# Column-sum buffer for the node degrees: its placement in SBUF and the ordering of its updates over the counting rounds

A Trainium2 kernel in raw Bass, reviewed for correctness before it was run.

## The reference

~~~python
import numpy as np
import jax
import jax.numpy as jnp
def _softmax(x, axis=-1):
    return jax.nn.softmax(x, axis=axis)
def _gelu(x):
    return jax.nn.gelu(x, approximate=True)
def _silu(x):
    return jax.nn.silu(x)
def _sigmoid(x):
    return jax.nn.sigmoid(x)
def _layernorm(x, axis=-1, eps=1e-05):
    m = jnp.mean(x, axis=axis, keepdims=True)
    v = jnp.var(x, axis=axis, keepdims=True)
    return (x - m) / jnp.sqrt(v + eps)
def _scatter_add(tgt, idx, src, axis=0):
    return tgt.at[idx].add(src)
def _segment_sum(src, seg, n):
    return jax.ops.segment_sum(src, seg, n)
kernel_name = 'mk_gps_d1_gnn_r8_0f00c7'
def setup_inputs(seed: int=0):
    np.random.seed(seed)
    _w = jnp.asarray
    def _rec_inputs():
        import jax
        import jax.numpy as jnp
        _gk = jax.random.key(seed)
        x = -8.776e-05 + 1 * jax.random.normal(jax.random.fold_in(_gk, 1), (1250, 512), jnp.float32)
        src = jax.random.randint(jax.random.fold_in(_gk, 2), (20000,), 0, 1250, jnp.int32)
        dst = jnp.minimum((1250 * jax.random.uniform(jax.random.fold_in(_gk, 3), (20000,)) ** 2.0).astype(jnp.int32), 9999)
        _o = jnp.argsort(dst, stable=True)
        src = src[_o]
        dst = dst[_o]
        return (x, src, dst)
    x, src, dst = _rec_inputs()
    def _L0_gnn_setup():
        import jax, jax.numpy as jnp
        import numpy as np
        N_NODES = 1250
        N_EDGES = 20000
        D_IN = 512
        D_OUT = 512
        key = jax.random.key(seed)
        k1, k2, k3 = jax.random.split(key, 3)
        x = jax.random.normal(k1, (N_NODES, D_IN), dtype=jnp.float32)
        W = jax.random.normal(k2, (D_IN, D_OUT), dtype=jnp.float32) * (1.0 / np.sqrt(D_IN))
        b = jnp.zeros((D_OUT,), dtype=jnp.float32)
        edge_index = jax.random.randint(k3, (2, N_EDGES), 0, N_NODES, dtype=jnp.int32)
        return {'x': x, 'W': W, 'b': b, 'edge_index': edge_index}
    _L0_gnn_all = _L0_gnn_setup()
    _L0_gnn_in = {k: v for k, v in _L0_gnn_all.items() if k in ('W', 'b')}
    del _L0_gnn_all
    def _L0_mix_setup():
        import jax, jax.numpy as jnp
        import numpy as np
        DIM = 512
        HEADS = 8
        HEAD_DIM = DIM // HEADS
        key = jax.random.key(seed)
        ks = jax.random.split(key, 9)
        B, T, C = (8, 1024, DIM)
        s = 1.0 / np.sqrt(C)
        x = jax.random.normal(ks[0], (B, T, C), dtype=jnp.float32)
        Wq = jax.random.uniform(ks[1], (C, C), jnp.float32, -s, s)
        bq = jax.random.uniform(ks[2], (C,), jnp.float32, -s, s)
        Wk = jax.random.uniform(ks[3], (C, C), jnp.float32, -s, s)
        bk = jax.random.uniform(ks[4], (C,), jnp.float32, -s, s)
        Wv = jax.random.uniform(ks[5], (C, C), jnp.float32, -s, s)
        bv = jax.random.uniform(ks[6], (C,), jnp.float32, -s, s)
        Wo = jax.random.uniform(ks[7], (C, C), jnp.float32, -s, s)
        bo = jax.random.uniform(ks[8], (C,), jnp.float32, -s, s)
        return {'x': x, 'Wq': Wq, 'bq': bq, 'Wk': Wk, 'bk': bk, 'Wv': Wv, 'bv': bv, 'Wo': Wo, 'bo': bo}
    _L0_mix_all = _L0_mix_setup()
    _L0_mix_in = {k: v for k, v in _L0_mix_all.items() if k in ('Wq', 'bq', 'Wk', 'bk', 'Wv', 'bv', 'Wo', 'bo')}
    del _L0_mix_all
    def _L0_ffn_setup():
        import jax, jax.numpy as jnp
        import numpy as np
        E, TOPK, H, DK, DV, D = (4, 2, 8, 64, 64, 512)
        B, L = (4, 1024)
        VDIM = H * DV
        def _silu(x):
            return x * jax.nn.sigmoid(x)
        def _l2norm(x):
            return x * jax.lax.rsqrt(jnp.sum(x * x, axis=-1, keepdims=True) + 1e-06)
        def _forward(h, Wq, Wgate, Wk, Wv, Wb, Wa, A_log, dt_bias, Wg, o_norm_weight, Wo):
            Bs, Ls, _ = h.shape
            scores = jax.nn.softmax((h @ Wgate).astype(jnp.float32), axis=-1)
            rw, sel = jax.lax.top_k(scores, TOPK)
            rw = rw / jnp.sum(rw, axis=-1, keepdims=True)
            bi = jnp.arange(Bs)[:, None, None]
            li = jnp.arange(Ls)[None, :, None]
            w_full = jnp.zeros((Bs, Ls, E), jnp.float32).at[bi, li, sel].set(rw)
            m = jnp.transpose(w_full > 0, (2, 0, 1))
            q = _l2norm(_silu(h @ Wq).reshape(Bs, Ls, H, DK))
            k = _l2norm(_silu(h @ Wk).reshape(Bs, Ls, H, DK))
            v = _silu(h @ Wv).reshape(Bs, Ls, H, DV)
            beta = jax.nn.sigmoid(h @ Wb)
            g = -jnp.exp(A_log) * jax.nn.softplus((h @ Wa).astype(jnp.float32) + dt_bias)
            beta_e = beta[None] * m[..., None]
            g_e = jnp.where(m[..., None], g[None], 0.0)
            scale = DK ** (-0.5)
            xs = (jnp.moveaxis(q, 1, 0), jnp.moveaxis(k, 1, 0), jnp.moveaxis(v, 1, 0), jnp.moveaxis(beta_e, 2, 0), jnp.moveaxis(g_e, 2, 0))
            def step(S, x):
                qt, kt, vt, bt, gt = x
                S = S * jnp.exp(gt)[..., None, None]
                kv = jnp.einsum('bhk,ebhkv->ebhv', kt, S)
                delta = (vt[None] - kv) * bt[..., None]
                S = S + kt[None, :, :, :, None] * delta[..., None, :]
                ot = jnp.einsum('bhk,ebhkv->ebhv', qt * scale, S)
                return (S, ot)
            S0 = jnp.zeros((E, Bs, H, DK, DV), jnp.float32)
            _, o = jax.lax.scan(step, S0, xs)
            o = jnp.moveaxis(o, 0, 2)
            core = jnp.einsum('ble,eblhv->blhv', w_full, o)
            gate = _silu((h @ Wg).reshape(Bs, Ls, H, DV))
            core = core * jax.lax.rsqrt(jnp.mean(core * core, axis=-1, keepdims=True) + 1e-05)
            core = core * o_norm_weight * gate
            return core.reshape(Bs, Ls, VDIM) @ Wo
        key = jax.random.key(seed)
        ks = jax.random.split(key, 12)
        std = 0.02
        h = jax.random.normal(ks[0], (B, L, D), jnp.float32)
        Wq = jax.random.normal(ks[1], (D, H * DK), jnp.float32) * std
        Wgate = jax.random.normal(ks[2], (D, E), jnp.float32) * std
        Wk = jax.random.normal(ks[3], (D, H * DK), jnp.float32) * std
        Wv = jax.random.normal(ks[4], (D, VDIM), jnp.float32) * std
        Wb = jax.random.normal(ks[5], (D, H), jnp.float32) * std
        Wa = jax.random.normal(ks[6], (D, H), jnp.float32) * std
        Wg = jax.random.normal(ks[7], (D, VDIM), jnp.float32) * std
        Wo = jax.random.normal(ks[8], (VDIM, D), jnp.float32) * std
        A = jax.random.uniform(ks[9], (H,), jnp.float32, 0.0001, 16.0)
        A_log = jnp.log(A)
        dt = jnp.exp(jax.random.uniform(ks[10], (H,), jnp.float32) * (np.float32(np.log(0.1)) - np.float32(np.log(0.001))) + np.float32(np.log(0.001)))
        dt = jnp.maximum(dt, 0.0001)
        dt_bias = dt + jnp.log(-jnp.expm1(-dt))
        o_norm_weight = jnp.ones((DV,), jnp.float32)
        return {'hidden_states': h, 'Wq': Wq, 'Wgate': Wgate, 'Wk': Wk, 'Wv': Wv, 'Wb': Wb, 'Wa': Wa, 'A_log': A_log, 'dt_bias': dt_bias, 'Wg': Wg, 'o_norm_weight': o_norm_weight, 'Wo': Wo}
    _L0_ffn_all = _L0_ffn_setup()
    _L0_ffn_in = {k: v for k, v in _L0_ffn_all.items() if k in ('Wq', 'Wgate', 'Wk', 'Wv', 'Wb', 'Wa', 'A_log', 'dt_bias', 'Wg', 'o_norm_weight', 'Wo')}
    del _L0_ffn_all
    return {'x': x, 'src': src, 'dst': dst, 'L0_gnn_W': _L0_gnn_in['W'], 'L0_gnn_b': _L0_gnn_in['b'], 'L0_mix_Wq': _L0_mix_in['Wq'], 'L0_mix_bq': _L0_mix_in['bq'], 'L0_mix_Wk': _L0_mix_in['Wk'], 'L0_mix_bk': _L0_mix_in['bk'], 'L0_mix_Wv': _L0_mix_in['Wv'], 'L0_mix_bv': _L0_mix_in['bv'], 'L0_mix_Wo': _L0_mix_in['Wo'], 'L0_mix_bo': _L0_mix_in['bo'], 'L0_ffn_Wq': _L0_ffn_in['Wq'], 'L0_ffn_Wgate': _L0_ffn_in['Wgate'], 'L0_ffn_Wk': _L0_ffn_in['Wk'], 'L0_ffn_Wv': _L0_ffn_in['Wv'], 'L0_ffn_Wb': _L0_ffn_in['Wb'], 'L0_ffn_Wa': _L0_ffn_in['Wa'], 'L0_ffn_A_log': _L0_ffn_in['A_log'], 'L0_ffn_dt_bias': _L0_ffn_in['dt_bias'], 'L0_ffn_Wg': _L0_ffn_in['Wg'], 'L0_ffn_o_norm_weight': _L0_ffn_in['o_norm_weight'], 'L0_ffn_Wo': _L0_ffn_in['Wo']}
def reference(x, src, dst, L0_gnn_W, L0_gnn_b, L0_mix_Wq, L0_mix_bq, L0_mix_Wk, L0_mix_bk, L0_mix_Wv, L0_mix_bv, L0_mix_Wo, L0_mix_bo, L0_ffn_Wq, L0_ffn_Wgate, L0_ffn_Wk, L0_ffn_Wv, L0_ffn_Wb, L0_ffn_Wa, L0_ffn_A_log, L0_ffn_dt_bias, L0_ffn_Wg, L0_ffn_o_norm_weight, L0_ffn_Wo):
    import jax
    import jax.numpy as jnp
    def _L0_gnn_ref(x, W, b, edge_index):
        import jax, jax.numpy as jnp
        import numpy as np
        N_NODES = 1250
        N_EDGES = 20000
        D_IN = 512
        D_OUT = 512
        N = x.shape[0]
        self_loops = jnp.arange(N, dtype=edge_index.dtype)
        src = jnp.concatenate([edge_index[0], self_loops])
        dst = jnp.concatenate([edge_index[1], self_loops])
        ones = jnp.ones(src.shape[0], dtype=x.dtype)
        deg = jax.ops.segment_sum(ones, dst, num_segments=N)
        dinv_sqrt = jnp.where(deg > 0, jax.lax.rsqrt(deg), 0.0)
        norm = dinv_sqrt[src] * dinv_sqrt[dst]
        h = x @ W
        msgs = h[src] * norm[:, None]
        agg = jax.ops.segment_sum(msgs, dst, num_segments=N)
        return jax.nn.relu(agg + b)
    def _L0_mix_ref(x, Wq, bq, Wk, bk, Wv, bv, Wo, bo):
        import jax, jax.numpy as jnp
        import numpy as np
        DIM = 512
        HEADS = 8
        HEAD_DIM = DIM // HEADS
        B, T, C = x.shape
        H, D = (HEADS, HEAD_DIM)
        def proj(W, b):
            return (x @ W.T + b).reshape(B, T, H, D).transpose(0, 2, 1, 3)
        Q = proj(Wq, bq)
        K = proj(Wk, bk)
        V = proj(Wv, bv)
        Q = jax.nn.elu(Q) + 1.0
        K = jax.nn.elu(K) + 1.0
        KV = jnp.einsum('bhnd,bhne->bhde', K, V)
        Q_KV = jnp.einsum('bhnd,bhde->bhne', Q, KV)
        K_sum = K.sum(axis=2)
        normalizer = jnp.einsum('bhnd,bhd->bhn', Q, K_sum)
        out = Q_KV / (normalizer[..., None] + 1e-06)
        out = out.transpose(0, 2, 1, 3).reshape(B, T, C)
        out = out @ Wo.T + bo
        return out
    def _L0_ffn_ref(hidden_states, Wq, Wgate, Wk, Wv, Wb, Wa, A_log, dt_bias, Wg, o_norm_weight, Wo):
        import jax, jax.numpy as jnp
        import numpy as np
        E, TOPK, H, DK, DV, D = (4, 2, 8, 64, 64, 512)
        B, L = (4, 1024)
        VDIM = H * DV
        def _silu(x):
            return x * jax.nn.sigmoid(x)
        def _l2norm(x):
            return x * jax.lax.rsqrt(jnp.sum(x * x, axis=-1, keepdims=True) + 1e-06)
        def _forward(h, Wq, Wgate, Wk, Wv, Wb, Wa, A_log, dt_bias, Wg, o_norm_weight, Wo):
            Bs, Ls, _ = h.shape
            scores = jax.nn.softmax((h @ Wgate).astype(jnp.float32), axis=-1)
            rw, sel = jax.lax.top_k(scores, TOPK)
            rw = rw / jnp.sum(rw, axis=-1, keepdims=True)
            bi = jnp.arange(Bs)[:, None, None]
            li = jnp.arange(Ls)[None, :, None]
            w_full = jnp.zeros((Bs, Ls, E), jnp.float32).at[bi, li, sel].set(rw)
            m = jnp.transpose(w_full > 0, (2, 0, 1))
            q = _l2norm(_silu(h @ Wq).reshape(Bs, Ls, H, DK))
            k = _l2norm(_silu(h @ Wk).reshape(Bs, Ls, H, DK))
            v = _silu(h @ Wv).reshape(Bs, Ls, H, DV)
            beta = jax.nn.sigmoid(h @ Wb)
            g = -jnp.exp(A_log) * jax.nn.softplus((h @ Wa).astype(jnp.float32) + dt_bias)
            beta_e = beta[None] * m[..., None]
            g_e = jnp.where(m[..., None], g[None], 0.0)
            scale = DK ** (-0.5)
            xs = (jnp.moveaxis(q, 1, 0), jnp.moveaxis(k, 1, 0), jnp.moveaxis(v, 1, 0), jnp.moveaxis(beta_e, 2, 0), jnp.moveaxis(g_e, 2, 0))
            def step(S, x):
                qt, kt, vt, bt, gt = x
                S = S * jnp.exp(gt)[..., None, None]
                kv = jnp.einsum('bhk,ebhkv->ebhv', kt, S)
                delta = (vt[None] - kv) * bt[..., None]
                S = S + kt[None, :, :, :, None] * delta[..., None, :]
                ot = jnp.einsum('bhk,ebhkv->ebhv', qt * scale, S)
                return (S, ot)
            S0 = jnp.zeros((E, Bs, H, DK, DV), jnp.float32)
            _, o = jax.lax.scan(step, S0, xs)
            o = jnp.moveaxis(o, 0, 2)
            core = jnp.einsum('ble,eblhv->blhv', w_full, o)
            gate = _silu((h @ Wg).reshape(Bs, Ls, H, DV))
            core = core * jax.lax.rsqrt(jnp.mean(core * core, axis=-1, keepdims=True) + 1e-05)
            core = core * o_norm_weight * gate
            return core.reshape(Bs, Ls, VDIM) @ Wo
        return _forward(hidden_states, Wq, Wgate, Wk, Wv, Wb, Wa, A_log, dt_bias, Wg, o_norm_weight, Wo)
    edge_index = jnp.stack([src, dst])
    xn = _layernorm(x, axis=-1)
    x = x + _L0_gnn_ref(xn, L0_gnn_W, L0_gnn_b, edge_index) + _L0_mix_ref(xn[None], L0_mix_Wq, L0_mix_bq, L0_mix_Wk, L0_mix_bk, L0_mix_Wv, L0_mix_bv, L0_mix_Wo, L0_mix_bo)[0]
    x = x + _L0_ffn_ref(_layernorm(x, axis=-1)[None], L0_ffn_Wq, L0_ffn_Wgate, L0_ffn_Wk, L0_ffn_Wv, L0_ffn_Wb, L0_ffn_Wa, L0_ffn_A_log, L0_ffn_dt_bias, L0_ffn_Wg, L0_ffn_o_norm_weight, L0_ffn_Wo)[0]
    return x
_drawn_inputs = setup_inputs
def setup_inputs(seed=0):
    import zlib
    import numpy as np
    out = dict(_drawn_inputs(seed))
    spreads = {'L0_gnn_b': (0.0, 0.1), 'L0_ffn_o_norm_weight': (1.0, 0.6)}
    factors = {'L0_mix_Wq': 8.0,
     'L0_mix_bq': 64.0,
     'L0_mix_Wk': 8.0,
     'L0_mix_bk': 64.0,
     'L0_mix_Wv': 6.147,
     'L0_mix_bv': 3.481,
     'L0_mix_Wo': 3.235,
     'L0_ffn_Wb': 3.529,
     'L0_ffn_Wa': 21.761,
     'L0_ffn_A_log': 2.704,
     'L0_ffn_dt_bias': 4.847}
    for name, (base, spread) in spreads.items():
        noise = np.random.default_rng([zlib.crc32(name.encode()), seed]).standard_normal(out[name].shape)
        drawn = base * np.exp(spread * noise) if base else spread * noise
        out[name] = jnp.asarray(drawn.astype(out[name].dtype))
    for name, factor in factors.items():
        out[name] = (out[name] * factor).astype(out[name].dtype)
    return out
~~~

## The kernel before

This version failed with a data race:

~~~text
RaceCondition: Single-core race (core 0)
WRITE(W) without proper synchronization with prior op READ(W) which is PE instruction #1161, but this WRITE is only synchronized with PE instructions through #1160. The current op is SDMA packets on HWDGE queue of SP (qSPDynamicHW) engines 0,1,2,3,4,5,6,7,8,9,10,11,12,13,14,15 (#23 on engine 0).
Prior Instruction I-1493 :  PE Matmult wait:S[counts_ready]>=1 out=[dt.float32@bank_set+3072:[[4096, 125], [1, 1]]] in=[dt.float32@ones_set:[[128, 125], [1, 1]], dt.float32@W_set+6144:[[10240, 125], [1, 125]]] start_tensor_calc=True stop_tensor_calc=True tile_size=(128, 128) tile_position=(0, 0) 
Current Instruction I-76 :  SP DMACopy out=[dt.float32@W_set+6144:[[10240, 128], [512, 4], [1, 512]]] in=[dt.float32@in_L0_ffn_Wg_set:[[512, 128], [65536, 4], [1, 512]]] queue=qSPDynamicHW mode=Copy oob_is_err=True cce_op=AluOpType.bypass single_packet=False ant_dge_precooked=True  update:S[W3_loaded]+=16
~~~

Parts that the change does not touch are left out, as marked.

~~~python
import concourse.bass as bass
from concourse import mybir
from contextlib import ExitStack
import numpy as np
N, D, H, DH = 1250, 512, 8, 64
P = 125
NT = N // P
KC = D // 128
NE = 20000
EPP = NE // P
E = 4
SLOTS = 2 * N
NCH = SLOTS // P
HH = H // 2
CW = HH * P
WB = 3
SC = 18
SW = NT * SC
PLACES = SC * 128
UC = 16
MAXR = -(-NE // PLACES)
ROUND_STEPS = 10
FILLS = 8
OW = 126
LEVELS = 6
QSEG = [(0, 418), (418, 416), (834, 416)]
G_FLOOR = -110.0
def consts():
    i = np.arange(P)
    row, col = i[:, None], i[None, :]
    parts = [row <= col, row > col, row < col]
    for lv in range(LEVELS):
        s = 1 << lv
        off = (row // (2 * s) == col // (2 * s)) & (row // s % 2 == 1) & (col // s % 2 == 0)
        parts.append((row == col).astype(np.float32) - off)
    off = (row // 2 == col // 2) & (row % 2 == 1) & (col % 2 == 0)
    parts.append(((row == col).astype(np.float32) - off).T)
    tri = np.concatenate([np.asarray(p, np.float32) for p in parts], axis=1)
    iota = np.tile(np.arange(N, dtype=np.float16), (128, 1))
    return {"ident": np.eye(128, dtype=np.float32), "tri": np.ascontiguousarray(tri), "iota": iota}
def gps_layer(nc, d, out):
    f32, i32, f16 = mybir.dt.float32, mybir.dt.int32, mybir.dt.float16
    ALU = mybir.AluOpType
    ACT = mybir.ActivationFunctionType
    AX = mybir.AxisListType.X
    ctx = ExitStack()
    with ctx:
        def sb(name, shape, dt=f32):
            return ctx.enter_context(nc.sbuf_tensor(name, shape, dt))
        def sem(name):
            return ctx.enter_context(nc.semaphore(name))
        qkv_slots = nc.dram_tensor("qkv_slots", [SLOTS, 3 * D], f32, kind="Internal").ap()
        gb_slots = nc.dram_tensor("gb_slots", [SLOTS, 2 * H], f32, kind="Internal").ap()
        o_slots = nc.dram_tensor("o_slots", [SLOTS, D], f32, kind="Internal").ap()
        x_all = sb("x_all", [P, NT, D])
        xT = sb("xT", [128, KC, N])
        big = sb("big", [128, NT * N])
        cnt = big[0:P, :].rearrange("p (t n) -> p t n", t=NT)
        qT = big[:, 0:KC * N].rearrange("p (k n) -> p k n", k=KC)
        hs = sb("hs", [P, NT, D])
        W = sb("W", [128, 5, KC, D])
        ident = sb("ident_sb", [128, 128])
        tri = sb("tri_sb", [P, (3 + LEVELS + 1) * P])
        iota = sb("iota_sb", [128, N], f16)
        ones = sb("ones", [128, 128])
        onesq = sb("onesq", [P, P])
        zeros16 = sb("zeros16", [P, 512], f16)
        phalf = sb("phalf", [P, 16 + 64])
        b_k, b_v, b_o = (big[0:P, KC * N + n * D:KC * N + (n + 1) * D] for n in range(3))
        b_g = sb("b_g", [P, D])
        b_q = sb("b_q", [128, KC])
        onorm = sb("onorm", [P, DH])
        alog = sb("alog", [P, H])
        dtb = sb("dtb", [P, H])
        wsm = sb("wsm", [128, KC, E + 2 * H])
        ei = sb("ei", [P, 2, EPP], i32)
        ef = sb("ef", [P, 2, EPP])
        stats = sb("stats", [P, NT, 6])
        mv = sb("mv", [P, NT, 2])
        rstd = sb("rstd", [P, NT])
        xn = sb("xn", [P, 2, D])
        tA = sb("tA", [128, 2, D])
        tB = sb("tB", [128, 2, D])
        tC = sb("tC", [128, 2, D])
        rows_all = sb("rows", [128, 6 * D])
        rows = rows_all[0:P, :].rearrange("p (a n) -> p a n", a=2)
        kvbd = sb("kvbd", [128, KC, 128])
        ksbd = sb("ksbd", [128, KC, 2])
        den = sb("den", [P, 2, H])
        dinv = sb("dinv", [P, NT])
        deg = sb("deg", [P, NT])
        xTf = xT[0:P, :, :].rearrange("p k n -> p (k n)")
        over = xTf[:, 0:11 * EPP].rearrange("p (b j) -> p b j", b=11)
        binm = xTf[:, 11 * EPP:21 * EPP].rearrange("p (b j) -> p b j", b=NT)
        seen = xTf[:, 21 * EPP:31 * EPP].rearrange("p (b j) -> p b j", b=NT)
        tAf = tA[0:P, :, :].rearrange("p a n -> p (a n)")
        e_row, e_col, e_loc, e_dst, e_tile, e_rank = (tAf[:, n * EPP:(n + 1) * EPP] for n in range(6))
        e_all = tAf[:, 0:4 * EPP].rearrange("p (a j) -> p a j", a=4)
        tBf = tB[0:P, :, :].rearrange("p a n -> p (a n)")
        e_int = tBf[:, 0:EPP].bitcast(i32)
        e_q = tBf[:, EPP:2 * EPP]
        e_ok = tBf[:, 600:600 + EPP]
        s_tile = tC[:, 1, 0:4 * SC].rearrange("p (w a j) -> p w a j", w=2, a=2)
        s_cols = tBf[:, 800:800 + 4 * UC].rearrange("p (a j) -> p a j", a=4)
        cnt_pb, off_pb, tot_b = (tBf[:, 400 + 16 * n:400 + 16 * n + NT] for n in range(3))
        over_r = tBf[:, 480:480 + MAXR - 1]
        n_max, n_r = tBf[:, 500:501], tBf[:, 502:503]
        rounds = sb("rounds", [P, 1], i32)
        srt = tC[:, 0, 0:2 * SW].rearrange("p (a n) -> p a n", a=2)
        rowsf = rows_all[:, :].bitcast(f16)
        oh_row = rowsf[0:P, 0:2 * 128].rearrange("p (u n) -> p u n", u=2)
        oh_col = rowsf[0:P, 256:256 + 4 * SW].rearrange("p (u n) -> p u n", u=2)
        Wf = W[:, :, :, :].rearrange("p w k n -> p (w k n)").bitcast(f16)
        oh_src = Wf[:, 0:WB * OW].rearrange("p (u n) -> p u n", u=WB)
        oh_dst = Wf[:, WB * OW:WB * (OW + N)].rearrange("p (u n) -> p u n", u=WB)
        csum = W[0:P, 3, :, :].rearrange("p k n -> p (k n)")[:, 0:N]
        TCOLS = ((0, 500), (500, 500), (1000, 250))
        LE, GT, LT = tri[:, 0:P], tri[:, P:2 * P], tri[:, 2 * P:3 * P]
        def level_mask(lv):
            return tri[:, (3 + lv) * P:(4 + lv) * P]
        mask1T = level_mask(LEVELS)
        lg = sb("lg", [P, NT, E + 2 * H])
        rt = big[0:P, 20 * CW:20 * CW + 10 * NT * H].rearrange("p (a t h) -> p a t h", a=10, t=NT)
        sc = sb("sc", [P, E, NT])
        rk = sb("rk", [P, E, NT])
        sel = sb("sel", [P, E, NT])
        pos = sb("pos", [P, E, NT])
        tots = sb("tots", [P, E * NT])
        offs = sb("offs", [P, E * NT])
        one40 = sb("one40", [P, E * NT])
        fst = sb("fst", [P, E, NT])
        t4 = sb("t4", [P, 4, E, NT])
        c_pos = sb("c_pos", [P, 2, NT])
        c_w = sb("c_w", [P, 2, NT])
        c_m = sb("c_m", [P, 2, NT])
        c_f = sb("c_f", [P, 2, NT])
        c_t = sb("c_t", [P, 2, NT])
        sp_t = sb("sp_t", [P, 4, NT])
        posi = sb("posi", [P, 2, NT], i32)
        gb = sb("gb", [P, NT, 2, 2 * H])
        nrm = sb("nrm", [P, 2, 2 * H])
        gbs = sb("gbs", [P, NCH, 2 * H])
        gs = sb("gs", [P, NCH, H])
        gam = sb("gam", [P, NCH, H])
        bet = sb("bet", [P, NCH, H])
        bdec = sb("bdec", [P, NCH, H])
        gtot = sb("gtot", [128, NCH, HH])
        state = sb("state", [128, HH, 2 * DH])
        ktile, qtile, vtile = rows[:, 0, 0:D], rows[:, 0, D:2 * D], rows[:, 0, 2 * D:3 * D]
        kdec = rows[:, 1, 0:D]
        zt = rows[:, 1, D:2 * D]
        ot = rows[:, 1, 2 * D:3 * D]
        sdec = sb("sdec", [128, HH, 2 * DH])
        def cmat(n, half, parts=P):
            at = (n * 2 + half) * CW
            return big[0:parts, at:at + CW].rearrange("p (h i) -> p h i", h=HH)
        RG, BM, DT, AT, PT, TT = range(6)
        BS, RES, T0 = 9, 10, 11
        UU = T0
        def cmat16(n, half):
            at = (12 + n // 2 * 2 + half) * CW + n % 2 * CW // 2
            return big[0:P, at:at + CW // 2].bitcast(f16).rearrange("p (h i) -> p h i", h=HH)
        T16, TT16, B16, AT16 = range(4)
        ident16 = big[0:P, 24 * CW:24 * CW + 64].bitcast(f16)[:, 0:P]
        kT2 = big[:, 16 * CW:17 * CW].rearrange("p (j n) -> p j n", j=HH)
        qT2 = big[:, 17 * CW:18 * CW].rearrange("p (j n) -> p j n", j=HH)
        bank = ctx.enter_context(nc.psum_tensor("bank", [128, 8, 512], f32))
        S = {n: sem(n) for n in (
            "x_loaded", "consts_loaded", "edges_loaded", "bias_loaded", "small_loaded",
            "eps_added", "rstd_done", "xn_done", "xT_psum", "xT_done",
            "proj_psum", "proj_sum", "proj_neg", "proj_exp", "proj_done", "kv_psum", "kv_done",
            "h_psum", "h_done", "att_psum", "att_done", "attT_psum", "attT_done",
            "mix_psum", "mix_done", "mix_added", "filled", "onehots_done", "cells_done", "sort_oh", "sort_used", "sorted", "rounds_done", "off_psum", "counts_ready", "round_step", "scalars", "tile_scalars", "at16_done", "bs_raw",
            "kT_psum", "kT_done", "qT_psum", "qT_done", "ks_psum", "y_ready", "og_done", "s_psum", "state_done",
            "onehots_used", "count_done", "loops_added", "deg_psum", "deg_done", "sums_done", "count_seen",
            "dinv_done", "hs_done", "agg_psum", "agg_sum", "agg_done",
            "logit_psum", "gate_step", "gate_exp", "pos_psum", "pos_ready",
            "f_psum", "f_act", "ss_done", "rn_done", "rows_done",
            "gb_loaded", "gb_ready", "decay_psum", "decay_exp", "scal_done",
            "k_loaded", "q_loaded", "v_loaded", "kdec_done", "sdec_done",
            "o_stored", "mixed", "f_ms", "f_rs", "f_gated", "fT_psum",
            "fT_done", "y_psum", "y_done", "ln_table", "vec_step", "gb_scattered", "vec_order", "ks_dec", "db_raw", "kk_psum", "tt1_done")}
        W_loaded = [sem(f"W{i}_loaded") for i in range(5)]
        HS = {n: [sem(f"{n}{h}") for h in range(2)] for n in (
            "rg_built", "bm_built", "e_psum", "dt_done",
            "kq_psum", "at_raw", "at_done", "pt_done", "a_psum",
            "m_psum", "m_done", "t_psum", "tt_psum", "t_done", "tt_done",
            "z_psum", "z_done", "o_psum", "o_done")}
        scattered, gathered, out_stored = ([sem(f"{n}{b}") for b in range(2)] for n in ("scattered", "gathered", "out_stored"))
        block = ctx.enter_context(nc.Block())
        class Step:
            def __init__(self, eng, s, base=0):
                self.eng, self.s, self.n, self.base = eng, s, 0, base
            def __call__(self, ins):
                self.n += 1
                ins.then_inc(self.s, 1)
                self.eng.wait_ge(self.s, self.base + self.n)
        def tt3(ap):
            return ap.rearrange("p (h e) -> p h e", e=DH)
        def bc(ap, n):
            return ap.unsqueeze(2).broadcast_to([ap.shape[0], ap.shape[1], n])
        def bm(ap, n):
            return ap.unsqueeze(1).broadcast_to([ap.shape[0], n, ap.shape[1]])
        def chunk(ap, c, h):
            return ap[:, bass.ds(c, 1), :].rearrange("p a (j b) -> p b (a j)", b=2)[:, h, :]
        def half(ap, h):
            return ap.rearrange("p (j b e) -> p b j e", b=2, e=DH)[:, h]
        def diag(ap, h):
            q = slice(DH * h, DH * h + DH)
            return ap[q, :, q]
        def prior(eng, s, n):
            if not (isinstance(n, int) and n == 0):
                eng.wait_ge(s, n)
        def settled(eng):
            eng.wait_ge(S["filled"], FILLS)
        def norm_tile(pool, t):
            pool.wait_ge(S["f_ms"], t + 1)
            nc.gpsimd.tensor_tensor(nrm[:, t % 2, 0:H], nrm[:, t % 2, 0:H], phalf[:, 0:H], ALU.pow).then_inc(S["f_rs"], 1)
        def mix_out(dve, V, t):
            dve.wait_ge(S["mix_psum"], t + 1)
            V.tensor_tensor(x_all[:, t, :], bank[0:P, 6 + t % 2, :], x_all[:, t, :], ALU.add).then_inc(S["mix_done"], 1)
            dve.wait_ge(S["mix_done"], t + 1)
            V.tensor_tensor(x_all[:, t, :], x_all[:, t, :], b_o[:, :], ALU.add).then_inc(S["mix_added"], 1)
        def last_sum(dve, V, t):
            dve.wait_ge(S["y_psum"], t + 1)
            if t >= 2:
                dve.wait_ge(out_stored[t % 2], 16 * (t // 2))
            V.tensor_tensor(tC[0:P, t % 2, :], bank[0:P, 6 + t % 2, :], x_all[:, t, :], ALU.add).then_inc(S["y_done"], 1)
        @block.sync
        def _(sp):
            sp.dma_start(x_all[:, :, :], d["x"].rearrange("(t p) d -> p t d", p=P)).then_inc(S["x_loaded"], 16)
# ... lines 232 to 277 left out
        def _(pe):
# ... lines 279 to 368 left out
            def count_round(r):
# ... lines 370 to 375 left out
                with pe.Fori(0, NT // 2) as i:
                    for p in range(2):
                        pe.wait_ge(S["count_done"], i * 2 + (r * NT + p + 1))
                        for j in range(SC):
                            pe.wait_ge(S["onehots_done"], i * (2 * SC) + (r * NT * SC + p * SC + j + 1))
# ... lines 381 to 383 left out
                            last.then_inc(S["onehots_used"], 1)
            for s, n in ((S["sort_used"], 2), (S["onehots_used"], WB), (S["count_done"], 2)):
                for _ in range(n):
                    mm(bank[:, 7, 0:128], zeros16[:, 0:128], zeros16[:, 0:128], start=True, stop=True).then_inc(s, 1)
# ... lines 388 to 390 left out
            with pe.If(n_rounds > 1):
                with pe.Fori(1, n_rounds) as r:
                    pe.wait_ge(S["count_done"], r * NT + 2)
                    count_round(r)
            pe.wait_ge(S["counts_ready"], 1)
            for t in range(NT):
                last = mm(bank[0:P, 6, t:t + 1], csum[:, t * P:(t + 1) * P], ones[0:P, 0:1], start=True, stop=True)
            last.then_inc(S["deg_psum"], 1)
            pe.wait_ge(S["loops_added"], NT)
# ... lines 400 to 562 left out
        def _(act):
            A = nc.scalar.activation
# ... lines 565 to 585 left out
            for t in range(NT):
                act.wait_ge(S["onehots_used"], WB + (t + 1) * SC)
                for k, (t0, n) in enumerate(TCOLS):
                    last = A(cnt[:, t, t0:t0 + n], bank[0:P, 3 * (t % 2) + k, 0:n], ACT.Copy)
                last.then_inc(S["count_done"], 1)
            copy_tiles(NT, NT)
            act.wait_ge(S["gate_exp"], 1)
# ... lines 593 to 655 left out
        def _(pool):
            G = nc.gpsimd
# ... lines 658 to 675 left out
            pool.wait_ge(S["mix_psum"], NT)
            pool.wait_ge(S["count_done"], 2 + 1)
            G.memset(csum, 1.0).then_inc(S["sums_done"], 1)
            for t in range(NT):
                pool.wait_ge(S["count_done"], 2 + t + 1)
                pool.wait_ge(S["sums_done"], t + 1)
                G.tensor_tensor(csum, csum, cnt[:, t, :], ALU.add).then_inc(S["sums_done"], 1)
            pool.wait_ge(S["counts_ready"], 1)
            for t in range(NT):
# ... lines 685 to 739 left out
        def _(dve):
            V = nc.vector
# ... lines 742 to 760 left out
                dve.wait_ge(S["proj_exp"], u + 1)
                V.scalar_tensor_tensor(dst, tA[0:rowsn, u % 2, 0:n], 0.0, tB[0:rowsn, u % 2, 0:n],
                                       ALU.max, ALU.add).then_inc(S["proj_done"], 1)
            for t in range(NT):
                dve.wait_ge(S["proj_psum"], t + 1)
                V.tensor_tensor(tA[0:P, t % 2, :], bank[0:P, t % 2, :], b_k[:, :], ALU.add).then_inc(S["proj_sum"], 1)
                dve.wait_ge(S["h_psum"], t + 1)
                if t >= 2:
                    dve.wait_ge(S["kv_psum"], t - 1)
                elif t == 0:
                    dve.wait_ge(S["xT_psum"], NT)
                V.tensor_tensor(xn[:, t % 2, :], bank[0:P, 2 + t % 2, :], b_v[:, :], ALU.add).then_inc(S["vec_step"], 1)
                finish(t, P, D, tC[0:P, t % 2, :])
            dve.wait_ge(S["kv_psum"], NT)
            dve.wait_ge(S["filled"], FILLS)
            for a in range(2):
                q = slice(64 * a, 64 * a + 64)
                V.tensor_copy(kvbd[q, :, q], bank[q, 4, :].rearrange("p (c n) -> p c n", c=KC)[:, :, q]).then_inc(S["kv_done"], 1)
                V.tensor_copy(ksbd[q, :, a:a + 1], bank[q, 5, 0:KC].unsqueeze(2)).then_inc(S["kv_done"], 1)
            u = NT
            for c in range(KC):
                for s0, n in QSEG:
                    dve.wait_ge(S["proj_psum"], u + 1)
                    dve.wait_ge(S["proj_done"], u - 1)
                    V.tensor_scalar(tA[:, u % 2, 0:n], bank[:, u % 2, 0:n], b_q[:, c:c + 1], None, ALU.add).then_inc(S["proj_sum"], 1)
                    if u > NT:
                        finish(u - 1, 128, prev[1], prev[0])
                    prev = (qT[:, c, s0:s0 + n], n)
                    u += 1
            finish(u - 1, 128, prev[1], prev[0])
            for t in range(NT):
                b = t % 2
                dve.wait_ge(S["att_psum"], t + 1)
                step(V.tensor_scalar(den[:, b, :], bank[0:P, 2 + b, 0:H], 1e-6, None, ALU.add))
                step(V.reciprocal(den[:, b, :], den[:, b, :]))
                if t >= 2:
                    dve.wait_ge(S["attT_psum"], t - 1)
                elif t == 0:
                    dve.wait_ge(S["proj_done"], u)
                V.tensor_tensor(tt3(tA[0:P, b, :]), tt3(bank[0:P, b, :]), bc(den[:, b, :], DH), ALU.mult).then_inc(S["att_done"], 1)
                if t >= 1:
                    mix_out(dve, V, t - 1)
            mix_out(dve, V, NT - 1)
            dve.wait_ge(S["edges_loaded"], 32)
            dve.wait_ge(S["attT_psum"], NT)
            dve.wait_ge(S["mix_psum"], NT)
            dve.wait_ge(S["h_psum"], 2 * NT)
            step(V.tensor_copy(ef[:, :, :], ei[:, :, :]))
            for b in range(NT + 1):
                step(V.tensor_scalar(over[:, b, :], ef[:, 0, :], float(P * b), None, ALU.is_ge))
            step(V.tensor_tensor(binm[:, :, :], over[:, 0:NT, :], over[:, 1:NT + 1, :], ALU.subtract))
            step(V.tensor_reduce(e_tile, over[:, 1:NT + 1, :].rearrange("p b j -> p j b"), AX, ALU.add))
            step(V.scalar_tensor_tensor(e_loc, e_tile, float(-P), ef[:, 0, :], ALU.mult, ALU.add))
            step(V.tensor_scalar(e_loc, e_loc, 1.0, None, ALU.add))
            step(V.tensor_copy(e_dst, ef[:, 1, :]))
            step(V.memset(over[:, 0:NT, :], 1.0))
            step(V.memset(over[:, 0:NT, 0:1], 0.0))
            flat = lambda a: a.rearrange("p b j -> p (b j)")
            step(V.tensor_tensor_scan(flat(seen), flat(over[:, 0:NT, :]), flat(binm), 0.0, ALU.mult, ALU.add))
            V.tensor_copy(cnt_pb, seen[:, :, EPP - 1]).then_inc(S["cells_done"], 1)
            dve.wait_ge(S["off_psum"], 1)
            step(V.tensor_copy(off_pb, bank[0:P, 6, 0:NT]))
            step(V.tensor_copy(tot_b, bank[0:P, 6, 64:64 + NT]))
            step(V.tensor_reduce(n_max, tot_b, AX, ALU.max))
            step(V.tensor_scalar(over_r, iota[0:P, 1:MAXR], float(PLACES), n_max, ALU.mult, ALU.is_lt))
            step(V.tensor_reduce(n_r, over_r, AX, ALU.add))
            V.tensor_scalar(rounds[:, :], n_r, 1.0, None, ALU.add).then_inc(S["rounds_done"], 1)
            step(V.tensor_tensor(seen[:, :, :], seen[:, :, :], bc(off_pb, EPP), ALU.add))
            step(V.tensor_tensor(seen[:, :, :], seen[:, :, :], binm[:, :, :], ALU.mult))
            step(V.tensor_reduce(e_rank, seen[:, :, :].rearrange("p b j -> p j b"), AX, ALU.add))
            step(V.tensor_scalar(e_rank, e_rank, -1.0, None, ALU.add))
            def count_round(r):
                s2 = Step(dve, S["round_step"], r * ROUND_STEPS)
                s2(V.tensor_copy(e_int, e_rank))
                s2(V.tensor_scalar(e_int, e_int, 7, None, ALU.arith_shift_right))
                s2(V.tensor_copy(e_q, e_int))
                s2(V.scalar_tensor_tensor(e_row, e_q, -128.0, e_rank, ALU.mult, ALU.add))
                s2(V.tensor_scalar(e_ok, e_rank, 0.0, None, ALU.is_ge))
                s2(V.scalar_tensor_tensor(e_ok, e_rank, float(PLACES), e_ok, ALU.is_lt, ALU.mult))
                s2(V.scalar_tensor_tensor(e_col, e_tile, float(SC), e_q, ALU.mult, ALU.add))
                s2(V.scalar_tensor_tensor(e_col, e_col, 1.0, e_ok, ALU.add, ALU.mult))
                s2(V.tensor_scalar(e_col, e_col, -1.0, None, ALU.add))
                V.tensor_scalar(e_rank, e_rank, float(-PLACES), None, ALU.add).then_inc(S["round_step"], 1)
                with dve.Fori(0, EPP // UC) as i:
                    settled(dve)
                    dve.wait_ge(S["round_step"], r * ROUND_STEPS + ROUND_STEPS)
                    dve.wait_ge(S["sort_used"], i * UC + (r * EPP + 2))
                    V.tensor_copy(s_cols[:, :, :], e_all[:, :, bass.ds(i * UC, UC)]).then_inc(S["scalars"], 1)
                    dve.wait_ge(S["scalars"], i + (r * (EPP // UC) + 1))
                    for u in range(UC):
                        w = u % 2
                        dve.wait_ge(S["sort_used"], i * UC + (r * EPP + u + 1))
                        V.tensor_scalar(oh_row[:, w, :], iota[0:P, 0:128], s_cols[:, 0, u:u + 1], None, ALU.is_equal)
                        for a in range(2):
                            last = V.tensor_scalar(oh_col[:, w, a * SW:(a + 1) * SW], iota[0:P, 0:SW], s_cols[:, 1, u:u + 1],
                                                   s_cols[:, 2 + a, u:u + 1], ALU.is_equal, ALU.mult)
                        last.then_inc(S["sort_oh"], 1)
                dve.wait_ge(S["sort_used"], r * EPP + (EPP + 2))
                V.tensor_scalar(srt[:, 0, :], bank[:, 5, 0:SW], -1.0, None, ALU.add).then_inc(S["sorted"], 1)
                V.tensor_copy(srt[:, 1, :], bank[:, 5, SW:2 * SW]).then_inc(S["sorted"], 1)
                with dve.Fori(0, NT // 2) as i:
                    for p in range(2):
                        settled(dve)
                        dve.wait_ge(S["sorted"], r * 2 + 2)
                        dve.wait_ge(S["onehots_used"], i * (2 * SC) + (r * NT * SC + p * SC + 1))
                        V.tensor_copy(s_tile[:, p], srt[:, :, bass.ds(i * (2 * SC) + p * SC, SC)]).then_inc(S["tile_scalars"], 1)
                        dve.wait_ge(S["tile_scalars"], i * 2 + (r * NT + p + 1))
                        for j in range(SC):
                            dve.wait_ge(S["onehots_used"], i * (2 * SC) + (r * NT * SC + p * SC + j + 1))
                            V.tensor_scalar(oh_src[:, j % WB, :], iota[:, 0:OW], s_tile[:, p, 0, j:j + 1], None, ALU.is_equal)
                            V.tensor_scalar(oh_dst[:, j % WB, :], iota[:, :], s_tile[:, p, 1, j:j + 1],
                                            None, ALU.is_equal).then_inc(S["onehots_done"], 1)
                        if not (isinstance(r, int) and r == 0):
                            settled(dve)
                            dve.wait_ge(S["onehots_used"], i * (2 * SC) + (r * NT * SC + (p + 1) * SC + WB))
                            for k, (t0, n) in enumerate(TCOLS):
                                cq = cnt[:, bass.ds(i * 2 + p, 1), t0:t0 + n].rearrange("p a n -> p (a n)")
                                V.tensor_tensor(csum[:, t0:t0 + n], bank[0:P, 3 * p + k, 0:n], csum[:, t0:t0 + n], ALU.add)
                                last = V.tensor_tensor(cq, bank[0:P, 3 * p + k, 0:n], cq, ALU.add)
                            last.then_inc(S["count_done"], 1)
            count_round(0)
            dve.wait_ge(S["count_done"], NT + 2)
            dve.wait_ge(S["sums_done"], NT + 1)
            dve.wait_ge(S["rounds_done"], 1)
            n_rounds = dve.value_load(rounds[0:1, 0:1], min_val=1, max_val=MAXR)
            with dve.If(n_rounds > 1):
                with dve.Fori(1, n_rounds) as r:
                    count_round(r)
            V.tensor_copy(n_r, n_max).then_inc(S["counts_ready"], 1)
            dve.wait_ge(S["deg_psum"], 1)
            V.tensor_copy(deg[:, :], bank[0:P, 6, 0:NT]).then_inc(S["deg_done"], 1)
            dve.wait_ge(S["dinv_done"], 1)
            for t in range(NT):
                if t == 0:
                    dve.wait_ge(S["h_done"], NT)
                V.tensor_scalar(hs[:, t, :], hs[:, t, :], dinv[:, t:t + 1], None, ALU.mult).then_inc(S["hs_done"], 1)
            for t in range(NT):
                b = t % 2
                dve.wait_ge(S["agg_psum"], t + 1)
                V.scalar_tensor_tensor(tA[0:P, b, :], bank[0:P, b, :], dinv[:, t:t + 1], b_g[:, :],
                                       ALU.mult, ALU.add).then_inc(S["agg_sum"], 1)
                dve.wait_ge(S["agg_sum"], t + 1)
                V.scalar_tensor_tensor(x_all[:, t, :], tA[0:P, b, :], 0.0, x_all[:, t, :],
                                       ALU.max, ALU.add).then_inc(S["agg_done"], 1)
            layer_norm(1, 0)
            dve.wait_ge(S["logit_psum"], 1)
            step(V.tensor_copy(lg[:, :, :], bank[0:P, 0, 0:NT * 20].rearrange("p (t n) -> p t n", t=NT)))
            step(V.tensor_reduce(sp_t[:, 0, :], lg[:, :, 0:E], AX, ALU.max))
            step(V.tensor_tensor(rt[:, 0, :, 0:E], lg[:, :, 0:E], bc(sp_t[:, 0, :], E), ALU.subtract))
            step(V.tensor_scalar(rt[:, 1, :, :], lg[:, :, E:E + H], -1.0, None, ALU.mult))
            step(V.tensor_tensor(rt[:, 5, :, :], lg[:, :, E + H:E + 2 * H], bm(dtb[:, :], NT), ALU.add))
            step(V.tensor_scalar(rt[:, 6, :, :], rt[:, 5, :, :], -1.0, None, ALU.mult))
            V.tensor_tensor(rt[:, 2, :, :], rt[:, 5, :, :], rt[:, 6, :, :], ALU.min).then_inc(S["gate_exp"], 1)
            dve.wait_ge(S["ln_table"], 4)
            V.tensor_scalar(rt[:, 3, :, :], rt[:, 2, :, :], 1.0, None, ALU.add).then_inc(S["gate_exp"], 1)
            dve.wait_ge(S["gate_exp"], 2)
            step(V.tensor_scalar(rt[:, 6, :, :], rt[:, 3, :, :], -1.0, None, ALU.add))
            step(V.tensor_tensor(rt[:, 6, :, :], rt[:, 2, :, :], rt[:, 6, :, :], ALU.subtract))
            step(V.reciprocal(rt[:, 7, :, :], rt[:, 3, :, :]))
            step(V.tensor_tensor(rt[:, 6, :, :], rt[:, 6, :, :], rt[:, 7, :, :], ALU.mult))
            dve.wait_ge(S["ln_table"], 5)
            step(V.tensor_tensor(rt[:, 6, :, :], rt[:, 6, :, :], rt[:, 4, :, :], ALU.add))
            step(V.scalar_tensor_tensor(rt[:, 6, :, :], rt[:, 5, :, :], 0.0, rt[:, 6, :, :], ALU.max, ALU.add))
            step(V.tensor_tensor(rt[:, 6, :, :], rt[:, 6, :, :], bm(rt[:, 9, 0, :], NT), ALU.mult))
            step(V.tensor_scalar(rt[:, 6, :, :], rt[:, 6, :, :], -1.0, G_FLOOR, ALU.mult, ALU.max))
            step(V.tensor_scalar(rt[:, 1, :, :], rt[:, 1, :, :], 1.0, None, ALU.add))
            step(V.reciprocal(rt[:, 8, :, :], rt[:, 1, :, :]))
            step(V.tensor_reduce(sp_t[:, 1, :], rt[:, 0, :, 0:E], AX, ALU.add))
            step(V.reciprocal(sp_t[:, 2, :], sp_t[:, 1, :]))
            step(V.tensor_tensor(sc[:, :, :], rt[:, 0, :, 0:E].rearrange("p t e -> p e t"), bm(sp_t[:, 2, :], E), ALU.mult))
            step(V.memset(rk[:, :, :], 0.0))
            for a in range(E):
                for b in range(a + 1, E):
                    step(V.tensor_tensor(t4[:, 0, 0, :], sc[:, a, :], sc[:, b, :], ALU.is_ge))
                    step(V.tensor_tensor(rk[:, b, :], rk[:, b, :], t4[:, 0, 0, :], ALU.add))
                    step(V.scalar_tensor_tensor(rk[:, a, :], rk[:, a, :], 1.0, t4[:, 0, 0, :], ALU.add, ALU.subtract))
            V.tensor_scalar(sel[:, :, :], rk[:, :, :], 1.5, None, ALU.is_lt).then_inc(S["gate_step"], 1)
            dve.wait_ge(S["gate_step"], 1)
            dve.wait_ge(S["pos_psum"], 1)
            step(V.tensor_copy(tots[:, :], bank[0:P, 1, 64:64 + E * NT]))
            step(V.tensor_tensor_scan(offs[:, :], one40[:, :], tots[:, :], 0.0, ALU.mult, ALU.add))
            step(V.tensor_tensor(offs[:, :], offs[:, :], tots[:, :], ALU.subtract))
            pf = pos[:, :, :].rearrange("p e t -> p (e t)")
            step(V.tensor_tensor(pf, bank[0:P, 1, 0:E * NT], offs[:, :], ALU.add))
            of = offs[:, :].rearrange("p (e t) -> p e t", e=E)[:, :, 0:1].broadcast_to([P, E, NT])
            step(V.tensor_tensor(fst[:, :, :], pos[:, :, :], of, ALU.is_equal))
            for c in range(2):
                step(V.tensor_scalar(t4[:, 0], rk[:, :, :], float(c), None, ALU.is_equal))
                for dst, src in ((c_pos, pos), (c_w, sc), (c_f, fst)):
                    step(V.tensor_tensor(t4[:, 1], t4[:, 0], src[:, :, :], ALU.mult))
                    step(V.tensor_reduce(dst[:, c, :], t4[:, 1].rearrange("p e t -> p t e"), AX, ALU.add))
            step(V.tensor_copy(posi[:, :, :], c_pos[:, :, :]))
            step(V.tensor_tensor(sp_t[:, 3, :], c_w[:, 0, :], c_w[:, 1, :], ALU.add))
            step(V.reciprocal(sp_t[:, 3, :], sp_t[:, 3, :]))
            step(V.tensor_tensor(c_w[:, :, :], c_w[:, :, :], bm(sp_t[:, 3, :], 2), ALU.mult))
            step(V.tensor_scalar(c_m[:, :, :], c_w[:, :, :], 0.0, None, ALU.is_gt))
            step(V.tensor_scalar(c_f[:, :, :], c_f[:, :, :], G_FLOOR, None, ALU.mult))
            for c in range(2):
                step(V.tensor_tensor(gb[:, :, c, 0:H], rt[:, 6, :, :], bc(c_m[:, c, :], H), ALU.mult))
                step(V.tensor_tensor(gb[:, :, c, 0:H], gb[:, :, c, 0:H], bc(c_f[:, c, :], H), ALU.add))
                step(V.tensor_tensor(gb[:, :, c, H:2 * H], rt[:, 8, :, :], bc(c_m[:, c, :], H), ALU.mult))
            V.tensor_copy(c_t[:, :, :], c_w[:, :, :]).then_inc(S["pos_ready"], 1)
            for t in range(NT):
                b = t % 2
                dve.wait_ge(S["f_act"], 4 * t + 2)
                qk = rows[:, b, 0:2 * D]
                sq = qT[0:P, 0:2, 0:D]
                if t >= 1:
                    dve.wait_ge(S["ss_done"], t)
                step(V.tensor_tensor(sq, qk.rearrange("p (a n) -> p a n", a=2), qk.rearrange("p (a n) -> p a n", a=2), ALU.mult))
                step(V.tensor_reduce(nrm[:, b, :].rearrange("p (a h) -> p a h", a=2), sq.rearrange("p a (h e) -> p a h e", e=DH), AX, ALU.add))
                V.tensor_scalar(nrm[:, b, :], nrm[:, b, :], 1e-6, None, ALU.add).then_inc(S["ss_done"], 1)
                dve.wait_ge(S["rn_done"], t + 1)
                V.scalar_tensor_tensor(tt3(qk[:, 0:D]), tt3(qk[:, 0:D]), DH ** -0.5, bc(nrm[:, b, 0:H], DH), ALU.mult, ALU.mult)
                dve.wait_ge(S["f_act"], 4 * t + 3)
                V.tensor_tensor(tt3(qk[:, D:2 * D]), tt3(qk[:, D:2 * D]), bc(nrm[:, b, H:2 * H], DH), ALU.mult).then_inc(S["rows_done"], 1)
            dve.wait_ge(S["gb_loaded"], 16)
            step(V.tensor_copy(gs[:, :, :], gbs[:, :, 0:H]))
            V.tensor_copy(bet[:, :, :], gbs[:, :, H:2 * H]).then_inc(S["gb_ready"], 1)
            dve.wait_ge(S["gb_ready"], 1)
            dve.wait_ge(S["decay_exp"], 1)
            V.tensor_tensor(bdec[:, :, :], bdec[:, :, :], bet[:, :, :], ALU.mult).then_inc(S["scal_done"], 1)
            pm = lambda n: bank[0:P, n, 0:CW].rearrange("p (h i) -> p h i", h=HH)
            def decay_beta(n):
                for h in range(2):
                    dve.wait_ge(HS["dt_done"][h], n + 1)
                    dve.wait_ge(HS["bm_built"][h], n * 2 + 1)
                    V.tensor_tensor(cmat(BS, h), cmat(DT, h), cmat(BS, h), ALU.mult).then_inc(S["bs_raw"], 1)
                for h in range(2):
                    dve.wait_ge(S["bs_raw"], n * 2 + (h + 1))
                    dve.wait_ge(HS["bm_built"][h], n * 2 + 2)
# ... lines 992 to 1068 left out
_SHARED = ("x", "src", "dst")
def kernel(**inputs):
# ... lines 1071 to 1080 left out
    for name, v in a.items():
        v = np.ascontiguousarray(v)
        arrays["in_" + name] = v
        d[name] = nc.dram_tensor("in_" + name, v.shape, mybir.dt.from_np(v.dtype), kind="ExternalInput").ap()
    out = nc.dram_tensor("out_0", (N, D), mybir.dt.float32, kind="ExternalOutput").ap()
# ... lines 1086 to 1089 left out
~~~

## The change

The in-degree of every node comes from `csum`, a running sum of the ten count tiles, which one short group of matmuls with `ones` then reduces over partitions. The change moves `csum` out of weight slot 3, which the load of `L0_ffn_Wg` refills early. It now lies in the part of `xT` that held the finished `over` scratch, so the weight load no longer has to wait for the degrees. A wait on `count_done` also orders each later-round update of `csum` after the one before it.

~~~diff
--- before.py
+++ after.py
@@ -112,9 +112,9 @@
         oh_col = rowsf[0:P, 256:256 + 4 * SW].rearrange("p (u n) -> p u n", u=2)
         Wf = W[:, :, :, :].rearrange("p w k n -> p (w k n)").bitcast(f16)
         oh_src = Wf[:, 0:WB * OW].rearrange("p (u n) -> p u n", u=WB)
         oh_dst = Wf[:, WB * OW:WB * (OW + N)].rearrange("p (u n) -> p u n", u=WB)
-        csum = W[0:P, 3, :, :].rearrange("p k n -> p (k n)")[:, 0:N]
+        csum = xTf[:, 0:N]
         TCOLS = ((0, 500), (500, 500), (1000, 250))
         LE, GT, LT = tri[:, 0:P], tri[:, P:2 * P], tri[:, 2 * P:3 * P]
         def level_mask(lv):
             return tri[:, (3 + lv) * P:(4 + lv) * P]
@@ -872,8 +872,9 @@
                                             None, ALU.is_equal).then_inc(S["onehots_done"], 1)
                         if not (isinstance(r, int) and r == 0):
                             settled(dve)
                             dve.wait_ge(S["onehots_used"], i * (2 * SC) + (r * NT * SC + (p + 1) * SC + WB))
+                            dve.wait_ge(S["count_done"], i * 2 + (r * NT + p + 2))
                             for k, (t0, n) in enumerate(TCOLS):
                                 cq = cnt[:, bass.ds(i * 2 + p, 1), t0:t0 + n].rearrange("p a n -> p (a n)")
                                 V.tensor_tensor(csum[:, t0:t0 + n], bank[0:P, 3 * p + k, 0:n], csum[:, t0:t0 + n], ALU.add)
                                 last = V.tensor_tensor(cq, bank[0:P, 3 * p + k, 0:n], cq, ALU.add)
~~~

## The check

The check is the build for the chip, then a run in the instruction-level simulator with its race detector on. The run must end, and the outputs must be finite and agree with the reference within bounds. The ways it can end:

A. it passes
B. a data race: two accesses to the same memory (SBUF, PSUM or DRAM) that nothing orders, a PSUM bank conflict among them
C. a semaphore race: a wait that different increments can meet, or an increment or clear that is not ordered with a wait and can change what the wait sees
D. deadlock or hang: instructions wait on each other for ever, whether the build finds the cycle, the simulator stops, or the run times out
E. NaN or inf turns up in an output or on the way
F. wrong values: finite, but they differ from the reference by more than the check allows
G. a read of memory that was never written or still holds another tile's data, or an access out of bounds
H. the build refuses the kernel: no space, an operand or instruction that the hardware rules do not allow, or a check of the builder such as low-precision accumulation
I. the chip stops the program with an error

## The review, before the run

**The reported race.** `csum` was `W[0:P, 3]`, and the W3 DMA was ordered only through PE #1160, just before the first degree matmul. With `csum = xTf[:, 0:N]`, nothing in the degree path touches slot 3. The one-hots use 3·(126+1250) = 4128 fp16, or 2064 fp32 columns. That is slot 0 and 16 columns of slot 1, so slot 3 is free.

**New neighbours in xT.** `csum` covers columns 0..1249. `over` covers 0..1759, `binm` 1760..3359 and `seen` 3360..4959, so only `over` is shared.
- The last read of `over` is the `tensor_tensor_scan`, which is followed by a `step` wait. `over_r` lies in `tBf`, not here.
- Pool's `G.memset(csum, 1.0)` waits for `count_done` ≥ 3, which is two PE dummies plus ACT's tile 0. The chain is scan, `onehots_done`, PE, `onehots_used` ≥ 3+18, ACT, Pool. This is ordered.
- First-half xT readers: DVE waits for `h_psum` ≥ 2·NT and `mix_psum` ≥ NT before it writes `over`, and Pool inherits that order.
- Second-half xT writers: `copy_tiles(NT, NT)` needs the second layer norm. That needs `agg_done`, `dinv_done` and `deg_psum`, so it follows the last `csum` read.

**csum updates.** The memset makes `sums_done` 1 and ten adds make it 11. DVE waits for `NT + 1` = 11 before any further round and before `counts_ready`. PE waits for `counts_ready` before it reads `csum`. These counts close.

**New wait.** Before tile 2i+p of round r, `count_done` is 2 + 10r + 2i + p. The wait asks for `i * 2 + (r * NT + p + 2)`, the same number. It is met by the previous tile and cannot deadlock. It also orders the read-modify-write on `csum` after the previous tile's. The names `oh_src` and `e_loc` indicate that row 0 of `ei` is the uniform `src`. Each tile then gets about 2000 edges (sd 42) against 2304 places, so `n_rounds` should be 1 and this code should not run.

**PSUM.** Degree matmuls write bank 6 after `counts_ready`. Both mix and `off_pb` have finished with that bank.

**Operands.** Partition start 0, 125 rows and fp32 are the same as before. `xTf` is defined before its use.

**Numerics of the degree: least trusted.** The memset sets every one of the 125 partitions of `csum` to 1.0. Each of Pool's adds uses a `cnt` tile without self-loops, because those are added to `cnt` after `counts_ready`.

PE then computes `mm(bank[0:P, 6, t:t + 1], csum[:, t * P:(t + 1) * P], ones[0:P, 0:1])`. The Trainium skill's page "TensorE: Matmul & The Clock Gate" gives lhsT.T @ rhs, so this sums over all 125 partitions. The result is in-degree + 125, where the reference wants in-degree + 1.

DVE takes it unchanged: `V.tensor_copy(deg[:, :], bank[0:P, 6, 0:NT])`. The step from `deg` to `dinv` is not shown, and only a subtraction of 124 there would repair it. The visible style is against that: `norm_tile` applies a plain `pow` with `phalf`, and offsets such as 1e-6 are added beforehand on DVE. An author who meant to subtract would also have had a simpler choice, a memset to 0 and +1 in the copy.

If nothing corrects it, a node of degree 12 gets a factor 136^-0.5 = 0.086 instead of 0.289. With similar degrees at both ends, the edge norm is too small by about 11. The GNN term nearly vanishes: finite, but far from the reference. The earlier run stopped at the race, so it is no evidence that these values were right.

Other races would have to lie in parts not shown. NaN is unlikely, since `deg` stays positive.

A 0.37, B 0.08, C 0.02, D 0.02, E 0.01, F 0.47, G 0.01, H 0.01, I 0.01

Forecast: F

## The result

The version gave wrong values.

~~~text
output 0 (1250, 512): relative error 1.805e-01 (under 2e-2 is asked for); farthest at (775, 427): -0.3345811069011688 for 1.0610241889953613
~~~

## The repair

A later version passed the same check. Against the failing version:

~~~diff
--- before.py
+++ after.py
@@ -669,19 +669,19 @@
                     pool.wait_ge(S["proj_done"], u - 1)
                 G.tensor_scalar(tB[0:P, u % 2, :], tA[0:P, u % 2, :], 0.0, None, ALU.min).then_inc(S["proj_neg"], 1)
             for u in range(NT, NT + KC * len(QSEG)):
                 n = QSEG[(u - NT) % 3][1]
                 pool.wait_ge(S["proj_sum"], u + 1)
                 pool.wait_ge(S["proj_done"], u - 1)
                 G.tensor_scalar(tB[:, u % 2, 0:n], tA[:, u % 2, 0:n], 0.0, None, ALU.min).then_inc(S["proj_neg"], 1)
             pool.wait_ge(S["mix_psum"], NT)
             pool.wait_ge(S["count_done"], 2 + 1)
-            G.memset(csum, 1.0).then_inc(S["sums_done"], 1)
+            G.memset(csum, 0.0).then_inc(S["sums_done"], 1)
             for t in range(NT):
                 pool.wait_ge(S["count_done"], 2 + t + 1)
                 pool.wait_ge(S["sums_done"], t + 1)
                 G.tensor_tensor(csum, csum, cnt[:, t, :], ALU.add).then_inc(S["sums_done"], 1)
             pool.wait_ge(S["counts_ready"], 1)
             for t in range(NT):
                 v = cnt[:, t, t * P:(t + 1) * P]
                 G.tensor_tensor(v, v, ident[0:P, 0:P], ALU.add).then_inc(S["loops_added"], 1)
             pool.wait_ge(S["deg_done"], 1)
@@ -883,19 +883,19 @@
             dve.wait_ge(S["count_done"], NT + 2)
             dve.wait_ge(S["sums_done"], NT + 1)
             dve.wait_ge(S["rounds_done"], 1)
             n_rounds = dve.value_load(rounds[0:1, 0:1], min_val=1, max_val=MAXR)
             with dve.If(n_rounds > 1):
                 with dve.Fori(1, n_rounds) as r:
                     count_round(r)
             V.tensor_copy(n_r, n_max).then_inc(S["counts_ready"], 1)
             dve.wait_ge(S["deg_psum"], 1)
-            V.tensor_copy(deg[:, :], bank[0:P, 6, 0:NT]).then_inc(S["deg_done"], 1)
+            V.tensor_scalar(deg[:, :], bank[0:P, 6, 0:NT], 1.0, None, ALU.add).then_inc(S["deg_done"], 1)
             dve.wait_ge(S["dinv_done"], 1)
             for t in range(NT):
                 if t == 0:
                     dve.wait_ge(S["h_done"], NT)
                 V.tensor_scalar(hs[:, t, :], hs[:, t, :], dinv[:, t:t + 1], None, ALU.mult).then_inc(S["hs_done"], 1)
             for t in range(NT):
                 b = t % 2
                 dve.wait_ge(S["agg_psum"], t + 1)
                 V.scalar_tensor_tensor(tA[0:P, b, :], bank[0:P, b, :], dinv[:, t:t + 1], b_g[:, :],
~~~

## Which parts matter

Each of these was run through the same check:

- only the part of the repair at lines 678 to 678 (from `G.memset(csum, 1.0).then_inc(S["sums_done"], 1)`) of the failing version: gave wrong values ("output 0 (1250, 512): relative error 3.185e-02 (under 2e-2 is asked for); farthest at (1127, 188): 3.478820323944092 for 2.881448984146118")
- only the part of the repair at lines 892 to 892 (from `V.tensor_copy(deg[:, :], bank[0:P, 6, 0:NT]).then_inc(S["deg_done"], 1`) of the failing version: gave wrong values, as before

## Why

**The fault.** The constant for the self-loop is put in on the wrong side of a sum over partitions. Pool starts the running sum with `G.memset(csum, 1.0).then_inc(S["sums_done"], 1)`, which sets each column to 1.0 on all 125 partitions. Ten adds of `cnt[:, t, :]` follow. These tiles hold edges only, because the identity is added to `cnt` after `counts_ready`.

PE then runs `mm(bank[0:P, 6, t:t + 1], csum[:, t * P:(t + 1) * P], ones[0:P, 0:1], start=True, stop=True)`. This contracts over the partitions, so each node gets its in-degree plus 125 · 1.0. DVE copies that unchanged with `V.tensor_copy(deg[:, :], bank[0:P, 6, 0:NT])`. The reference appends one self-loop per node, so its degree is in-degree + 1. Every degree is 124 too large.

**The arithmetic behind the message.** `dst` is drawn as 1250·u², so node k expects about 20000 / (2·√(1250·k)) edges. For node 775 that is about 10. The right degree is then about 11 and the computed one about 135, so its `dinv` factor is about 0.086 where about 0.30 is wanted.

An edge between two such nodes is weighted about 12 times too lightly. Heavily used low-numbered nodes suffer less, with several hundred edges at node 0. Every edge weight shrinks, the values stay finite, and the relative error is 1.805e-01. Reading the message as got for expected, -0.33 for 1.06 fits a value that lost a positive contribution. The FFN comes after it, so that single element agrees with the fault but does not prove it.

**The repair.** It has two lines, and the runs of parts show that both are needed.
- With only `G.memset(csum, 0.0)`, the degree is the in-degree without the self-loop. Node 1127 expects about 8 edges, so an edge between similar nodes is about 12% too heavy. The error falls to 3.185e-02, still above 2e-2, and the reported element is now too large (3.48 for 2.88).
- With only the `V.tensor_scalar(..., 1.0, None, ALU.add)` form, the degree is in-degree + 126. That run gave wrong values as before.
- Together they give in-degree + 1, and the check passes. The constant now enters once, after the partition sum. This is a cure: the computed quantity becomes the one the reference defines.

**What has nothing to do with it.** The two edits under review, `csum = xTf[:, 0:N]` and the wait on `count_done` at `i * 2 + (r * NT + p + 2)`, are unchanged in the version that passed. They neither caused the wrong values nor needed undoing. The 1.0 memset and the plain copy already stood in the version that failed with the race. That version stopped before its values were compared, so the arithmetic fault came to light only once the race was gone.

**Not settled.** What error the earlier version would have shown without its race was not run. The number of counting rounds taken is not printed. By the expected load of about 2000 edges per tile against 2304 places it should be one, in which case the added wait was never exercised.

## On a chip

Yes: a chip would compute the same wrong degrees, because the fault is plain arithmetic that involves no timing. This rests on the code and on the Trainium skill's page "TensorE: Matmul & The Clock Gate", which gives a matmul as lhsT.T @ rhs, a sum over all the partitions; no chip run is shown.

## The review in hindsight

The review was right and named the cause. The deciding step was to follow the unchanged chain memset, add, matmul, copy by value: "this sums over all 125 partitions. The result is in-degree + 125, where the reference wants in-degree + 1." It also saw that "The earlier run stopped at the race, so it is no evidence that these values were right", which kept attention on lines outside the diff. Its remedy, "a memset to 0 and +1 in the copy", is the repair that passed. Its closing of the `csum` races also held as far as the check exercised it: the passing version keeps the new placement and the new wait, though with a single counting round that wait would not have run.

The remaining doubt was whether the step from `deg` to `dinv` subtracts 124. It leaned on the style of the code shown elsewhere and kept 0.37 for a pass, a fair hedge. Its estimate that the edge norm is too small by about 11 fits typical nodes; edges from heavily used nodes are hurt less, which it did not work out.

## What to carry to other kernels

When a running sum will later be reduced over partitions, count how many partitions its initial value stands on: a per-node constant written on all of them is multiplied by that number. Add such a constant once, after the reduction, and check the total against the reference's own definition. A version that stopped at a race has not had its values checked, so after a fix for ordering, trace the arithmetic of the same buffer as well. When a wrong constant is removed, make sure the term it stood for is still added: here the zero memset alone still failed at 3.185e-02.
